# A change to a kernel

A Trainium2 kernel in raw Bass. Each change is traced through the code before it is run; then its result is given, and at the end why.

## The inputs

From the reference program:

~~~python
kernel_name = 'mk_gnn_preln_d2_gnn_r32_e559c8'
~~~

The reference program's inputs, by name, type and shape:

~~~text
x: float32 [512, 1024]
src: int32 [8192]
dst: int32 [8192]
edge_weight: float32 [8192]
L0_gnn_W_hh: float32 [2048, 1024]
L0_gnn_b_hh: float32 [1024]
L0_gnn_W_oo: float32 [2048, 1024]
L0_gnn_b_oo: float32 [1024]
L0_gnn_W_ho: float32 [2048, 1024]
L0_gnn_b_ho: float32 [1024]
L0_gnn_W_a: float32 [1024, 1]
L0_gnn_b_a: float32 [1]
L0_gnn_W_hn: float32 [2048, 1024]
L0_gnn_b_hn: float32 [1024]
L0_gnn_W_on: float32 [2048, 1024]
L0_gnn_b_on: float32 [1024]
L1_gnn_W: float32 [1024, 1024]
L1_gnn_b: float32 [1024]
~~~

## The kernel

This version passes the check below. Parts that the changes do not touch are left out, as marked.

~~~python
from contextlib import ExitStack
import concourse.bass as bass
from concourse import mybir
from concourse.alu_op_type import AluOpType as ALU
# ... lines 5 to 15 stand in the diff
    first = 16
# ... lines 17 to 23 left out
        self.eng, self.sem, self.n = eng, sem, 0
# ... lines 25 to 28 left out
def build(nc, x, src, dst, edge_w, W_hh, b_hh, W_oo, b_oo, W_ho, b_ho, W_a, b_a, W_hn, b_hn, W_on, b_on,
          W_1, b_1, out):
    N, D = x.shape
    E = src.shape[0]
    B, K, T = N // P, D // P, E // P
    H = D // 2
    CT = 8
    NC = T // CT
    CE = CT * P
    RUNS = tile_order(T)
    TE = T - TILE_HH
    kind_of = lambda i: 0 if i < T - TILE_OO else 1
    kinds = [(W_ho, b_ho), (W_oo, b_oo)]
    UNITS = 2 * len(kinds)
    C_TOP = K * UNITS
    C_HH = C_TOP + 2 * K
    C_BOT = C_HH + 2 * K
    C_L1 = C_BOT + 2 * K
    C_END = C_L1 + K
    def chunk_rows(c):
        if c < C_TOP:
            u, k = c // K, c % K
            w, row = kinds[u // 2][0], (u % 2) * D + k * P
        elif C_HH <= c < C_BOT:
            w, row = W_hh, (c - C_HH) * P
        elif c < C_L1:
            bottom = c >= C_BOT
            q, k = (c - (C_BOT if bottom else C_TOP)) // K, c % K
            w, row = (W_hn if bool(q) != bottom else W_on), bottom * D + k * P
        else:
            w, row = W_1, (c - C_L1) * P
# ... lines 60 to 66 stand in the diff
                n *= d
            at = place[0] if over is None else over
            t = nc.alloc_sbuf_tensor_at(name, shape, dt, offset=at)
            if over is None:
                place[0] += (n + 31) // 32 * 32
                assert place[0] <= nc.sbuf_usable_end, (name, place[0])
            return t, at
        def sem(name):
# ... lines 75 to 84 stand in the diff
        pair_size = 2 * (3 + 1) * N * 2
# ... lines 86 to 120 stand in the diff
        w_col, at = sb("w_col", [P, T, 4], BF16)
        part16, _ = sb("part16", [P, T], BF16)
        rest, _ = sb("rest", [P, T], F32, over=at)
        at_w = at
        logit, at = sb("logit", [P, T], F32)
        ex, _ = sb("ex", [P, T], F32, over=at)
        lb, _ = sb("lb", [P, T], F32)
        lifted, _ = sb("lifted", [P, 2, 32], F32)
        liftT, _ = sb("liftT", [P, 2, 32], F32)
        me, _ = sb("me", [P, T], F32, over=at_w + T * 4)
        ba_rep, _ = sb("ba_rep", [P, 1], F32)
        ones_f, _ = sb("ones_f", [P, 1], F32)
        nhalf, _ = sb("nhalf", [P, B], F32)
        stats, _ = sb("stats", [P, B, 2, 6], F32)
# ... lines 135 to 141 stand in the diff
        wsum, _ = sb("wsum", [P, B], F32)
        w_out, _ = sb("w_out", [P, B], F32)
        f_dst, _ = sb("f_dst", [P, B], F32)
        f_src, _ = sb("f_src", [P, B], F32)
        rden, _ = sb("rden", [P, B], F32)
        mx, _ = sb("mx", [P, B], F32)
        mrest, _ = sb("mrest", [P, B], F32)
        mpart, _ = sb("mpart", [P, B, 3], BF16)
        table = [[nc.dram_tensor(f"table{k}{s}", [N, D], F32, kind="Internal").ap() for s in range(2)]
# ... lines 151 to 163 stand in the diff
        consts = sem("consts"); own = sem("dve_step"); consts2 = sem("pool_consts_own")
        idsf_ready = sem("idsf_ready"); idsT_ready = sem("idsT_ready"); ids_ready = sem("ids_ready")
# ... lines 166 to 172 stand in the diff
        wsum_ready = sem("wsum_ready"); wdeg_ready = sem("wdeg_ready"); fac_ready = sem("fac_ready")
        mpart_ready = sem("mpart_ready"); me_done = sem("me_done"); arg_ready = sem("arg_ready"); ex_ready = sem("ex_ready")
        adjT_hi_done = sem("adjT_hi_done"); adjT_lo_done = sem("adjT_lo_done")
# ... lines 176 to 182 stand in the diff
        def bank_ready(eng, unit, j):
# ... lines 184 to 189 left out
            elif unit == TOP:
                if j in (1, 7):
                    eng.wait_ge(chunk_used, first + (2 * K if j == 1 else K))
                else:
                    eng.wait_ge(bank_done, before + (j - 1 if j > 1 else 6))
            elif j == (3 if unit == HH else 7):
# ... lines 196 to 210 stand in the diff
        block = ctx.enter_context(nc.Block())
        AB = ((0, 0), (0, 1), (1, 0))
        fT, wS, hn, adjT = (fT_hi, fT_lo), (w_hi, w_lo), (hn_hi, hn_lo), (adjT_hi, adjT_lo)
        @block.sync
        def _(sp):
            for b in range(B):
                sp.dma_start(xf[:, b, :], x[b * P:(b + 1) * P, :]).then_inc(x_in[b], 16)
            for a, arr in enumerate((src, dst, edge_w)):
                tgt = ids_row[:, a, :] if a < 2 else ids_rowf[:, a, :]
# ... lines 220 to 240 stand in the diff
                    e = 8 * u + j
# ... lines 242 to 278 stand in the diff
            pool.iota(node_no[:, :], [[1, N]], base=0, channel_multiplier=0,
# ... lines 280 to 289 left out
            def power(n, dst_t, src_t, ready, done):
                pool.wait_ge(ready, n)
# ... lines 292 to 338 stand in the diff
                pool.wait_ge(adj_done, T // 2 + pair - (RING - 1))
# ... lines 340 to 345 left out
        def _(act):
            def dst_rep_load(c):
                i0 = c * CT
                for p0, t0, n in RUNS:
# ... lines 350 to 360 stand in the diff
                act.activation(xf[:, b, :], xf[:, b, :], ACT.Relu).then_inc(h_ready, 1)
            hi(1)
            for f in range(K):
# ... lines 364 to 415 stand in the diff
                if first_pair + pair >= RING:
# ... lines 417 to 423 left out
                part = pick_src[slot][:, tiles[0]:2, :]
# ... lines 425 to 437 left out
            for pair in range(EARLY, T // 2):
                pick(pair, (1,), T // 2)
                if pair % CT == CT - 1:
                    act.wait_ge(h_back, 16)
                    b = pair // CT
                    act.activation(hn_hi[:, b, :], hf[:, b, :], ACT.Copy).then_inc(hn_hi_done, 1)
# ... lines 444 to 479 stand in the diff
            def norm_stats(blocks, arrived=None):
                for b in blocks:
                    if arrived is not None:
                        dve.wait_ge(arrived[b], 16)
                    for n in range(2):
                        ins = dve.bn_stats(stats[:, b, n, :], xf[:, b, n * H:(n + 1) * H])
# ... lines 486 to 500 stand in the diff
                                  ALU.mult).then_inc(h_pre, 1)
# ... lines 502 to 532 left out
            for f in range(K):
                dve.wait_ge(fT_hi_done, f + 1)
                dve.tensor_tensor(fT_lo[:, f, :], bank[f][:, :], fT_hi[:, f, :].bitcast(F32), ALU.subtract
# ... lines 536 to 543 stand in the diff
                dve.wait_ge(edge_done, min(z, TE))
                if c == NC - 1:
                    dve.wait_ge(hh_logits, TILE_HH)
                step(dve.tensor_scalar(lb[:, a:z], logit[:, a:z], ba_rep[:, 0:1], None, ALU.add))
                step(dve.tensor_scalar(lifted[:, c % 2, 0:CT], lb[:, a:z], BIG, None, ALU.add))
                if c >= 2:
                    dve.wait_ge(lift_out, 16 * 4 * (c - 1))
                dve.transpose(liftT[:, c % 2, :], lifted[:, c % 2, :]).then_inc(lift_ready, 1)
            def chunk_max(c):
                dve.wait_ge(lift_in, 16 * (c + 1))
# ... lines 554 to 560 stand in the diff
                dve.wait_ge(bias_in[kind % 2], 16 * (kind // 2 + 1))
# ... lines 562 to 600 stand in the diff
                    bank_ready(dve, TOP, j)
                    dve.tensor_tensor(xf[:, m, n * H:(n + 1) * H], bank[j][:, :],
                                      bias[:, 0 if m < BLOCK_H else 1, n * H:(n + 1) * H], ALU.add).then_inc(evac, 1)
            def low_of_edges(side):
                for g in range(K // 2):
                    dve.wait_ge(hh_hi_done, side * (K // 2) + g + 1)
# ... lines 607 to 640 stand in the diff
                if first_pair + pair >= RING:
                    dve.wait_ge(adj_done, first_pair + pair - (RING - 1))
                lo_b, hi_b = dve.snap((word >> (4 * k)) & 3), dve.snap((word >> (4 * k + 2)) & 3)
                with dve.Fori(lo_b, hi_b + 1) as b:
                    for r in range(2):
                        t = pair * 2 + r
                        dve.scalar_tensor_tensor(pick_dst[slot][:, r, :, bass.ds(b * P, P)],
                                                 node_no[:, None, bass.ds(b * P, P)].broadcast_to([P, 3, P]),
                                                 ids_f[:, 1, t:t + 1], parts[:, :, t:t + 1].broadcast_to([P, 3, P]),
# ... lines 650 to 665 stand in the diff
# ... lines 666 to 675 left out
            for b in range(B):
# ... lines 677 to 683 stand in the diff
            step(dve.tensor_scalar(deg_out[:, :], sums[:, :, 0], 1.0, None, ALU.max))
            step(dve.tensor_reduce(mrest[:, :], sums[:, :, 1:4], AX.X, ALU.add))
            step(dve.tensor_scalar(mrest[:, :], mrest[:, :], TINY, None, ALU.max))
            dve.tensor_tensor(w_out[:, :], mrest[:, :], deg_out[:, :], ALU.mult).then_inc(wdeg_ready, 1)
            dve.wait_ge(fac_ready, 1)
            for b in range(B):
# ... lines 690 to 696 stand in the diff
# ... lines 697 to 709 left out
            for b in range(B):
                dve.tensor_scalar(adj[:, b, :], bank[b][:, :], rden[:, b:b + 1], None, ALU.mult).then_inc(adj_ready, 1)
            def low_of(dst_t, s, psum, hi_t, hi_sem, hi_n, done):
                dve.wait_ge(hi_sem, hi_n)
# ... lines 714 to 728 stand in the diff
                for n in range(2):
                    j, a, z = 2 * m + n, n * H, (n + 1) * H
# ... lines 731 to 743 left out
            def second_h_lo(m):
                dve.wait_ge(hn_hi_done, B + m + 1)
                dve.scalar_tensor_tensor(hn_lo[:, m, :], hf[:, m, :], 0.0, hn_hi[:, m, :].bitcast(F32), ALU.max,
# ... lines 747 to 754 stand in the diff
                root(m)
# ... lines 756 to 776 stand in the diff
# ... lines 777 to 815 left out
            for k in range(K):
                chunk(C_TOP + k, k, k % 4, range(2, 8), 8 * UNITS - 8)
            for k in range(K):
# ... lines 819 to 825 stand in the diff
                    else:
                        pe.wait_ge(hh_lo_done, g + 1)
                    for i in range(2):
# ... lines 829 to 835 stand in the diff
            for k in range(2 * K):
                if k == K - 2:
                    transpose_edges(1)
                side = k // K
# ... lines 840 to 896 left out
# ... lines 897 to 903 stand in the diff
# ... lines 904 to 968 left out
~~~

## The check

Each version is built for the chip and then run in the instruction-level simulator with its race detector on. The run must end, and the outputs must be finite and agree with the reference within bounds. A version can fail by a data race, a semaphore race, a deadlock, NaN or inf, wrong values, a read of memory that it has not written, or a refusal by the build. The simulator fills memory that was never written with NaN and refuses most reads of bytes that still belong to an earlier tile.

## Change 1, to the kernel above

~~~diff
--- before.py
+++ after.py
@@ -5,11 +5,13 @@
 ACT = mybir.ActivationFunctionType
 AX = mybir.AxisListType
 F32, F32R, BF16, F16 = mybir.dt.float32, mybir.dt.float32r, mybir.dt.bfloat16, mybir.dt.float16
-F8, I32 = mybir.dt.float8e4, mybir.dt.int32
+F8, U8, I32 = mybir.dt.float8e4, mybir.dt.uint8, mybir.dt.int32
 P = 128
 EPS = 1e-5
 TINY = 1e-30
 BIG = float(2 ** 20)
+MARK = 64.0
+MARK_F8 = 2.0
 TILE_HH, TILE_OO = 2, 12
 BLOCK_H = 1
 def tile_order(T):
@@ -60,7 +62,7 @@
         return w[row:row + P, :]
     with ExitStack() as ctx:
         place = [(nc.sbuf_base + 31) // 32 * 32]
-        size = {F32: 4, F32R: 4, I32: 4, BF16: 2, F16: 2, F8: 1}
+        size = {F32: 4, F32R: 4, I32: 4, BF16: 2, F16: 2, U8: 1}
         def sb(name, shape, dt, over=None):
             n = size[dt]
             for d in shape[1:]:
@@ -75,10 +77,14 @@
             return ctx.enter_context(nc.semaphore(name))
         banks = ctx.enter_context(nc.psum_tensor("banks", [P, 8 * H], F32))
         bank = [banks[:, i * H:(i + 1) * H] for i in range(8)]
-        xf, _ = sb("xf", [P, B, D], F32)
+        xf, at = sb("xf", [P, B, D], F32)
+        STAGE = 8
+        stage, _ = sb("stage", [P, STAGE, H], F32, over=at)
         fT_hi, _ = sb("fT_hi", [P, K, N], F32R)
         fT_lo, _ = sb("fT_lo", [P, K, N], F32R)
-        w_raw, _ = sb("w_raw", [P, 2, D], F32)
+        SLOTS = 4
+        w_raw, at = sb("w_raw", [P, SLOTS, D], F32)
+        out_stage, _ = sb("out_stage", [P, 8, H], F32, over=at)
         w_hi, at = sb("w_hi", [P, 4, D], F32R)
         w_lo, _ = sb("w_lo", [P, 4, D], F32R)
         RING = 4
@@ -86,35 +92,35 @@
         pick_dst = [sb(f"pick_dst{r}", [P, 2, 3, N], BF16, over=at + r * pair_size)[0] for r in range(RING)]
         pick_src = [sb(f"pick_src{r}", [P, 2, N], BF16, over=at + r * pair_size + 2 * 3 * N * 2)[0]
                     for r in range(RING)]
-        member, at = sb("member", [P, B, E], BF16)
+        member, at = sb("member", [P, B, E], U8)
         hn_hi, _ = sb("hn_hi", [P, B, D], F32R, over=at)
         hn_lo, _ = sb("hn_lo", [P, B, D], F32R, over=at + B * D * 4)
         hf, _ = sb("hf", [P, B, D], F32, over=at + 2 * B * D * 4)
         adjwT, _ = sb("adjwT", [P, B, N], F32, over=at + 3 * B * D * 4)
-        ROWS = 6
-        rows, at = sb("rows", [P, ROWS, D], F32)
-        dst_rep, _ = sb("dst_rep", [P, ROWS, CE], I32, over=at)
-        adjT_hi, _ = sb("adjT_hi", [P, B, N], F32R, over=at)
-        adjT_lo, _ = sb("adjT_lo", [P, B, N], F32R, over=at + B * N * 4)
-        stage, at = sb("stage", [P, 4, H], F32)
-        h_edge, _ = sb("h_edge", [P, TILE_HH, D], F32, over=at)
+        ROWS, REPS = 5, 6
+        rows, at = sb("rows", [P, ROWS, 2, D], F32)
+        dst_rep, _ = sb("dst_rep", [P, REPS, CE], I32, over=at)
+        adjT_hi, _ = sb("adjT_hi", [P, B, N], F32R, over=at + ROWS * 2 * D * 4 - 2 * B * N * 4)
+        adjT_lo, _ = sb("adjT_lo", [P, B, N], F32R, over=at + ROWS * 2 * D * 4 - B * N * 4)
+        h_edge, at = sb("h_edge", [P, 2, TILE_HH, D], F32)
         adj, _ = sb("adj", [P, B, N], F32, over=at)
         wa_rep, _ = sb("wa_rep", [P, D], F32)
         bias, at = sb("bias", [P, 2, D], F32)
-        masked, _ = sb("masked", [P, CE], BF16, over=at + D * 4)
+        masked, _ = sb("masked", [P, CE], U8)
         lift, at = sb("lift", [P, CE], F32)
+        tally, _ = sb("tally", [P, E // 2], U8, over=at)
         ids_row, _ = sb("ids_row", [T, 2, P], I32, over=at)
         ids_rowf, _ = sb("ids_rowf", [T, 3, P], F32, over=at + 2 * P * 4)
-        e_part, at = sb("e_part", [P, 3, T], F32)
-        pair_row, _ = sb("pair_row", [1, 3, T // 2], F32, over=at)
-        nibble, _ = sb("nibble", [1, T // 8, 4], F32, over=at + 3 * T // 2 * 4)
+        e_part, at_e = sb("e_part", [P, 3, T], F32)
+        pair_row, _ = sb("pair_row", [1, 3, T // 2], F32, over=at_e)
+        nibble, _ = sb("nibble", [1, T // 8, 4], F32, over=at_e + 3 * T // 2 * 4)
         ident, _ = sb("ident", [P, P], F32)
         node_no, _ = sb("node_no", [P, N], F16)
         zeros, _ = sb("zeros", [P, P], BF16)
         ids_f, _ = sb("ids_f", [P, 3, T], F32)
         ids_i, _ = sb("ids_i", [P, 2, T], I32)
         node_id, _ = sb("node_id", [P, B], F32)
-        w_part, _ = sb("w_part", [P, 3, T], F32)
+        w_part, _ = sb("w_part", [P, 3, T], F32, over=at_e)
         pair_end, _ = sb("pair_end", [P, T], BF16)
         tile_lo, _ = sb("tile_lo", [T, 2], F32)
         pair_word, _ = sb("pair_word", [1, T // 8], I32)
@@ -135,7 +141,7 @@
         mv, _ = sb("mv", [P, B, 2], F32)
         veps, _ = sb("veps", [P, B], F32)
         rstd, _ = sb("rstd", [P, B], F32)
-        count, _ = sb("count", [P, B, NC], F32)
+        count, _ = sb("count", [P, B, 2], F32)
         cmax, _ = sb("cmax", [P, B, NC], F32)
         deg_in, _ = sb("deg_in", [P, B], F32)
         deg_out, _ = sb("deg_out", [P, B], F32)
@@ -151,13 +157,13 @@
                  for k in range(3)]
         h_row = nc.dram_tensor("h_row", [N, D], F32, kind="Internal").ap()
         lift_row = nc.dram_tensor("lift_row", [NC, CT, P], F32, kind="Internal").ap()
-        h_out = sem("h_out"); hh_in = [sem(f"hh_in{r}") for r in range(TILE_HH)]; hhT_ready = sem("hhT_ready"); hh_hi_done = sem("hh_hi_done"); hh_lo_done = sem("hh_lo_done"); hh_logits = sem("hh_logits"); h_back = sem("h_back")
+        h_out = sem("h_out"); hh_in = [[sem(f"hh_in{side}{r}") for r in range(TILE_HH)] for side in range(2)]; hhT_ready = sem("hhT_ready"); hh_hi_done = sem("hh_hi_done"); hh_lo_done = sem("hh_lo_done"); hh_logits = sem("hh_logits"); h_back = sem("h_back")
         words_ready = sem("words_ready"); x_in = [sem(f"x_in{b}") for b in range(B)]
         ids_in = sem("ids_in"); wa_in = sem("wa_in")
-        dst_in = [sem(f"dst_in{s}") for s in range(ROWS)]
+        dst_in = [sem(f"dst_in{s}") for s in range(REPS)]
         bias_in = [sem(f"bias_in{s}") for s in range(2)]
-        w_in = [sem(f"w_in{s}") for s in range(2)]
-        stored = [sem(f"stored{s}") for s in range(4)]
+        w_in = [sem(f"w_in{s}") for s in range(SLOTS)]
+        stored = [sem(f"stored{s}") for s in range(STAGE)]
         row_in = [sem(f"row_in{s}") for s in range(ROWS)]
         hi_done = sem("hi_done"); lo_done = sem("lo_done"); chunk_used = sem("chunk_used")
         bank_done = sem("bank_done"); evac = sem("evac")
@@ -166,7 +172,7 @@
         var_ready = sem("var_ready"); rstd_ready = sem("rstd_ready")
         h_pre = sem("h_pre"); h_ready = sem("h_ready"); hT_ready = sem("hT_ready")
         fT_hi_done = sem("fT_hi_done"); fT_lo_done = sem("fT_lo_done")
-        member_done = sem("member_done"); edge_done = sem("edge_done")
+        member_done = sem("member_done"); count_done = sem("count_done"); edge_done = sem("edge_done")
         lift_ready = sem("lift_ready"); lift_out = sem("lift_out"); lift_in = sem("lift_in"); max_done = sem("max_done")
         pair_ready = sem("pair_ready"); odd_ready = sem("odd_ready"); even_ready = sem("even_ready"); own_act = sem("act_step"); adj_done = sem("adj_done"); adj_full = sem("adj_full")
         adj_ready = sem("adj_ready"); adjT_done = sem("adjT_done"); adjwT_ready = sem("adjwT_ready")
@@ -176,7 +182,7 @@
         hn_hi_done = sem("hn_hi_done"); hn_lo_done = sem("hn_lo_done")
         z_done = sem("z_done"); x_again = sem("x_again")
         x2_step = sem("x2_step"); t_ready = sem("t_ready"); out_ready = sem("out_ready")
-        out_stored = [sem(f"out_stored{s}") for s in range(4)]
+        out_stored = sem("out_stored")
         TOP, HH, BOT, L1 = UNITS, UNITS + 1, UNITS + 2, UNITS + 3
         first_chunk = {TOP: C_TOP, HH: C_HH, BOT: C_BOT, L1: C_L1}
         done_before = {TOP: 7 * UNITS, HH: 7 * UNITS + 6, BOT: 7 * UNITS + 9, L1: 7 * UNITS + 15}
@@ -196,15 +202,32 @@
                 eng.wait_ge(chunk_used, first + (2 * K if unit == HH else K))
             else:
                 eng.wait_ge(bank_done, before + j + 1)
-        MIX = 34
+        MIX = 48
+        EDGES_BY = [0] * C_BOT
+        for c in range(20, C_BOT):
+            if c < 28:
+                n = 2 * (c - 19)
+            elif c < 36:
+                n = 16 + min(2 * (c - 27), 13 + (c - 34))
+            elif c < C_HH:
+                n = 30 + min(c - 35, 10)
+            else:
+                n = min(40 + (c - C_HH + 1) // 2, MIX)
+            EDGES_BY[c] = n
+        LIFT_AFTER = (24, 28, 33, 38, 46, C_HH + 15)
+        SEND_AFTER = (26, 30, 34, 40, 47, C_HH + 15)
+        FETCH_AFTER = (27, 31, 36, 42, C_HH, C_HH + 15)
+        MAX_AFTER = (29, 34, 38, 45, C_HH + 8)
         def pairs_after(i):
-            return range(i, i + 1) if i < TE - MIX - 1 else range(i, T // 2)
+            return range(2 * i, 2 * i + 2) if i < TE - MIX - 1 else range(2 * i, T // 2)
+        SP_LIFT = 6
         def send_lift(eng, c):
             eng.wait_ge(lift_ready, c + 1)
             for a in range(0, P, 32):
                 eng.dma_start(lift_row[c, :, a:a + 32], liftT[a:a + CT, c % 2, :]).then_inc(lift_out, 16)
         def fetch_lift(eng, c):
             eng.wait_ge(lift_out, 16 * 4 * (c + 1))
+            eng.wait_ge(count_done, 2 * B)
             if c >= 1:
                 eng.wait_ge(max_done, B * c)
             eng.dma_start(lift[:, :], lift_row[c].rearrange("t p -> (t p)").partition_broadcast(P)).then_inc(lift_in, 16)
@@ -220,21 +243,21 @@
                 for i0, t0, n in RUNS:
                     sp.dma_start(tgt[i0:i0 + n], arr[t0 * P:(t0 + n) * P].rearrange("(t p) -> t p", p=P)).then_inc(ids_in, 16)
             def load(c):
-                if c >= 2:
-                    sp.wait_ge(lo_done, c - 1)
-                sp.dma_start(w_raw[:, c % 2, :], chunk_rows(c)).then_inc(w_in[c % 2], 16)
+                if c >= SLOTS:
+                    sp.wait_ge(lo_done, c - SLOTS + 1)
+                sp.dma_start(w_raw[:, c % SLOTS, :], chunk_rows(c)).then_inc(w_in[c % SLOTS], 16)
             def load_bias(n, vec):
                 sp.dma_start(bias[:, n % 2, :], vec.partition_broadcast(P)).then_inc(bias_in[n % 2], 16)
-            load(0)
-            load(1)
+            LEAD = 7
+            for c in range(SLOTS):
+                load(c)
             sp.dma_start(wa_rep[:, :], W_a.rearrange("d o -> (d o)").partition_broadcast(P)).then_inc(wa_in, 16)
             sp.dma_start(ba_rep[:, :], b_a.partition_broadcast(P)).then_inc(wa_in, 16)
             load_bias(0, b_ho)
             load_bias(1, b_oo)
-            for c in range(2, K + 6):
-                if c == K:
-                    sp.wait_ge(h_ready, B)
-                    sp.dma_start(h_row.rearrange("(b p) d -> p b d", p=P), xf[:, :, :]).then_inc(h_out, 16)
+            sp.wait_ge(h_ready, B)
+            sp.dma_start(h_row.rearrange("(b p) d -> p b d", p=P), xf[:, :, :]).then_inc(h_out, 16)
+            for c in range(SLOTS, K + LEAD):
                 load(c)
             for u in range(UNITS):
                 for j in range(8):
@@ -242,37 +265,35 @@
                     sp.wait_ge(evac, e + 1)
                     m, n = j // 2, j % 2
                     sp.dma_start(table[u // 2][u % 2][m * P:(m + 1) * P, n * H:(n + 1) * H],
-                                 stage[:, e % 4, :]).then_inc(stored[e % 4], 16)
+                                 stage[:, e % STAGE, :]).then_inc(stored[e % STAGE], 16)
                 if u % 2 == 1:
                     load_bias(2 + u // 2, (b_hn, b_on)[u // 2])
-                for c in range(K * (u + 1) + 6, K * (u + 2) + 6):
+                for c in range(K * (u + 1) + LEAD, K * (u + 2) + LEAD):
                     load(c)
-            for c in range(C_TOP + 6 + K, C_HH + 6):
+            for c in range(C_TOP + LEAD + K, C_HH + LEAD):
                 load(c)
             sp.wait_ge(evac, 8 * UNITS + 8)
             load_bias(4, b_hh)
-            for c in range(C_HH + 6, C_BOT + 2):
+            for c in range(C_HH + LEAD, C_BOT + SLOTS):
                 load(c)
-            fetch_lift(sp, 3)
-            for c in range(4, NC):
+            for c in range(SP_LIFT, NC):
                 send_lift(sp, c)
                 fetch_lift(sp, c)
             sp.wait_ge(me_done, 1)
             load_bias(5, b_1)
             sp.dma_start(hf[:, :, :], h_row.rearrange("(b p) d -> p b d", p=P)).then_inc(h_back, 16)
             sp.wait_ge(hn_lo_done, B)
-            for c in range(C_BOT + 2, C_BOT + 6):
+            for c in range(C_BOT + SLOTS, C_BOT + K):
                 load(c)
             for b in range(B):
                 sp.dma_start(hf[:, b, :], x[b * P:(b + 1) * P, :]).then_inc(x_again, 16)
-            for c in range(C_BOT + 6, C_END):
+            for c in range(C_BOT + K, C_END):
                 load(c)
             for j in range(8):
                 m, n = j // 2, j % 2
                 sp.wait_ge(out_ready, j + 1)
-                sp.dma_start(out[m * P:(m + 1) * P, n * H:(n + 1) * H], stage[:, j % 4, :]).then_inc(out_stored[j % 4], 16)
-            for s in range(4):
-                sp.wait_ge(out_stored[s], 32)
+                sp.dma_start(out[m * P:(m + 1) * P, n * H:(n + 1) * H], out_stage[:, j, :]).then_inc(out_stored, 16)
+            sp.wait_ge(out_stored, 16 * 8)
         @block.gpsimd
         def _(pool):
             pool.memset(ident[:, :], 0.0).then_inc(consts2, 1)
@@ -292,47 +313,29 @@
                 pool.tensor_tensor(dst_t[:, :], src_t[:, :], nhalf[:, :], ALU.pow).then_inc(done, 1)
             power(1, rstd, veps, var_ready, rstd_ready)
             pool.wait_ge(ids_ready, 1)
-            def fetch_src(i, kind, s, lap):
-                pool.indirect_dma_start(out=rows[:, s, :], out_offset=None, in_=table[kind][0],
-                                        in_offset=bass.IndirectOffsetOnAxis(ap=ids_i[:, 0, i:i + 1], axis=0)
-                                        ).then_inc(row_in[s], 16)
-            def add_dst(i, kind, s, lap):
-                pool.wait_ge(row_in[s], lap * 32 + 16)
-                pool.indirect_dma_start(out=rows[:, s, :], out_offset=None, in_=table[kind][1],
-                                        in_offset=bass.IndirectOffsetOnAxis(ap=ids_i[:, 1, i:i + 1], axis=0),
-                                        compute_op=ALU.add).then_inc(row_in[s], 16)
+            def fetch(i):
+                kind, slot = kind_of(i), i % ROWS
+                if i >= ROWS:
+                    pool.wait_ge(edge_done, i - ROWS + 1)
+                for side in range(2):
+                    pool.indirect_dma_start(out=rows[:, slot, side, :], out_offset=None, in_=table[kind][side],
+                                            in_offset=bass.IndirectOffsetOnAxis(ap=ids_i[:, side, i:i + 1], axis=0)
+                                            ).then_inc(row_in[slot], 16)
             def tables_stored(kind):
-                for s in range(4):
-                    pool.wait_ge(stored[s], 16 * 4 * (kind + 1))
-            tables_stored(0)
-            AHEAD = 3
-            def step(i):
-                j = i + AHEAD
-                if j < TE:
-                    if kind_of(j) != kind_of(j - 1):
-                        tables_stored(kind_of(j))
-                    if j >= ROWS:
-                        pool.wait_ge(edge_done, j - ROWS + 1)
-                    fetch_src(j, kind_of(j), j % ROWS, j // ROWS)
-                add_dst(i, kind_of(i), i % ROWS, i // ROWS)
-            for i in range(AHEAD):
-                fetch_src(i, 0, i, 0)
-            def fetch_h(side):
+                for s in range(STAGE):
+                    pool.wait_ge(stored[s], 16 * 2 * (kind + 1))
+            pool.wait_ge(h_out, 16)
+            for side in range(2):
                 for r in range(TILE_HH):
                     i = TE + r
-                    pool.indirect_dma_start(out=h_edge[:, r, :], out_offset=None, in_=h_row,
+                    pool.indirect_dma_start(out=h_edge[:, side, r, :], out_offset=None, in_=h_row,
                                             in_offset=bass.IndirectOffsetOnAxis(ap=ids_i[:, side, i:i + 1], axis=0)
-                                            ).then_inc(hh_in[r], 16)
+                                            ).then_inc(hh_in[side][r], 16)
+            tables_stored(0)
             for i in range(TE):
-                if i == 22:
-                    for s in range(4):
-                        pool.wait_ge(stored[s], 2 * 16 * UNITS)
-                    pool.wait_ge(h_out, 16)
-                    fetch_h(0)
-                if i == 29:
-                    pool.wait_ge(hhT_ready, K // 2)
-                    fetch_h(1)
-                step(i)
+                if i and kind_of(i) != kind_of(i - 1):
+                    tables_stored(kind_of(i))
+                fetch(i)
             power(1, f_dst, wsum, wsum_ready, fac_ready)
             power(1, f_src, w_out, wdeg_ready, fac_ready)
             for pair in range(T // 2):
@@ -350,11 +353,13 @@
                     a, z = max(i0, p0), min(i0 + CT, p0 + n)
                     if a < z:
                         t = t0 + a - p0
-                        act.dma_start(dst_rep[:, c % ROWS, (a - i0) * P:(z - i0) * P],
-                                      dst[t * P:(t + z - a) * P].partition_broadcast(P)).then_inc(dst_in[c % ROWS], 16)
+                        act.dma_start(dst_rep[:, c % REPS, (a - i0) * P:(z - i0) * P],
+                                      dst[t * P:(t + z - a) * P].partition_broadcast(P)).then_inc(dst_in[c % REPS], 16)
             def hi(c):
-                act.wait_ge(w_in[c % 2], 16 * (c // 2 + 1))
-                act.activation(w_hi[:, c, :], w_raw[:, c % 2, :], ACT.Copy).then_inc(hi_done, 1)
+                act.wait_ge(w_in[c % SLOTS], 16 * (c // SLOTS + 1))
+                if c >= 4:
+                    act.wait_ge(chunk_used, c - 3)
+                act.activation(w_hi[:, c % 4, :], w_raw[:, c % SLOTS, :], ACT.Copy).then_inc(hi_done, 1)
             hi(0)
             for b in range(B):
                 act.wait_ge(h_pre, b + 1)
@@ -364,52 +369,52 @@
                 act.wait_ge(hT_ready, f + 1)
                 act.activation(fT_hi[:, f, :], bank[f][:, :], ACT.Copy).then_inc(fT_hi_done, 1)
             hi(2)
-            for c in range(ROWS):
+            for c in range(REPS):
                 dst_rep_load(c)
             hi(3)
-            def hi_quad(c0, lap):
-                for r in range(4):
-                    act.wait_ge(w_in[r % 2], lap * 32 + 16 * (r // 2 + 1))
-                    act.wait_ge(chunk_used, c0 + (r - 3))
-                    act.activation(w_hi[:, r, :], w_raw[:, r % 2, :], ACT.Copy).then_inc(hi_done, 1)
             def evacuate(u):
+                if u == 0:
+                    act.wait_ge(h_out, 16)
                 for j in range(8):
                     e = 8 * u + j
                     bank_ready(act, u, j)
-                    if e >= 4:
-                        act.wait_ge(stored[e % 4], 16 * (e // 4))
-                    act.activation(stage[:, e % 4, :], bank[j][:, :], ACT.Copy).then_inc(evac, 1)
-            for u in range(UNITS):
-                with act.Fori(2 * u + 1, 2 * u + 3) as q:
-                    hi_quad(q * 4, q)
-                if u == 0:
-                    for c in range(ROWS, NC):
-                        act.wait_ge(member_done, c - ROWS + 1)
-                        dst_rep_load(c)
-                if u % 2 == 0:
-                    evacuate(u)
-            send_lift(act, 0)
-            with act.Fori(2 * UNITS + 1, 2 * UNITS + 3) as q:
-                hi_quad(q * 4, q)
-            fetch_lift(act, 0)
-            send_lift(act, 1)
-            hi_quad(C_HH - 4, C_HH // 4 - 1)
+                    if e >= STAGE:
+                        act.wait_ge(stored[e % STAGE], 16 * (e // STAGE))
+                    act.activation(stage[:, e % STAGE, :], bank[j][:, :], ACT.Copy).then_inc(evac, 1)
+            def count_nodes(half, b):
+                act.wait_ge(member_done, (half + 1) * NC // 2)
+                if half or b:
+                    act.wait_ge(count_done, half * B + b)
+                act.activation(tally[:, :], member[:, b, half * (E // 2):(half + 1) * (E // 2)], ACT.Copy,
+                               accum_out=count[:, b, half:half + 1]).then_inc(count_done, 1)
             def high_of_edges(side):
                 for g in range(K // 2):
                     act.wait_ge(hhT_ready, side * (K // 2) + g + 1)
                     act.activation(fT_hi[:, 2 * g:2 * g + 2, side * 2 * P:(side + 1) * 2 * P],
                                    bank[4 + g].rearrange("p (f e) -> p f e", f=2), ACT.Copy).then_inc(hh_hi_done, 1)
-            hi_quad(C_HH, C_HH // 4)
-            act.wait_ge(chunk_used, C_HH)
-            high_of_edges(0)
-            hi_quad(C_HH + 4, C_HH // 4 + 1)
-            high_of_edges(1)
-            fetch_lift(act, 1)
-            send_lift(act, 2)
-            with act.Fori(C_HH // 4 + 2, C_HH // 4 + 4) as q:
-                hi_quad(q * 4, q)
-            fetch_lift(act, 2)
-            send_lift(act, 3)
+            sends = {after: c for c, after in enumerate(SEND_AFTER)}
+            fetches = {after: c for c, after in enumerate(FETCH_AFTER)}
+            for c in range(4, C_BOT):
+                if c == C_HH + 4:
+                    act.wait_ge(chunk_used, C_HH)
+                    high_of_edges(0)
+                if c == C_HH + 8:
+                    high_of_edges(1)
+                hi(c)
+                if c == 11:
+                    for r in range(REPS, NC):
+                        act.wait_ge(member_done, r - REPS + 1)
+                        dst_rep_load(r)
+                if c in (11, 27):
+                    evacuate((c - 11) // K)
+                if c in (15, 16, 17, 18):
+                    count_nodes(0, c - 15)
+                if c in (20, 21, 22, 23):
+                    count_nodes(1, c - 20)
+                if c in sends:
+                    send_lift(act, sends[c])
+                if c in fetches:
+                    fetch_lift(act, fetches[c])
             mine = [0]
             def pick(pair, tiles, first_pair):
                 slot = pair % RING
@@ -444,36 +449,39 @@
             for s in range(B):
                 act.wait_ge(adjT_done, B + s + 1)
                 act.activation(adjT_hi[:, s, :], bank[4 + s][:, :], ACT.Copy).then_inc(adjT_hi_done, 1)
-            hi_quad(C_BOT, C_BOT // 4)
+            for c in range(C_BOT, C_BOT + 4):
+                hi(c)
             for f in range(K):
                 act.wait_ge(z_done, f + 1)
                 act.activation(fT_hi[:, f, :], bank[f][:, :], ACT.Copy).then_inc(fT_hi_done, 1)
             act.wait_ge(adjwT_ready, B)
             for s in range(B):
                 act.activation(adjT_hi[:, s, :], adjwT[:, s, :], ACT.Copy).then_inc(adjT_hi_done, 1)
-            with act.Fori(C_BOT // 4 + 1, C_L1 // 4) as q:
-                hi_quad(q * 4, q)
+            for c in range(C_BOT + 4, C_L1):
+                hi(c)
             for b in range(B):
                 act.wait_ge(h_pre, B + b + 1)
                 act.activation(hn_hi[:, b, :], hf[:, b, :], ACT.Relu).then_inc(hn_hi_done, 1)
-            hi_quad(C_L1, C_L1 // 4)
+            for c in range(C_L1, C_L1 + 4):
+                hi(c)
             for f in range(K):
                 act.wait_ge(z_done, K + f + 1)
                 act.activation(fT_hi[:, f, :], bank[f][:, :], ACT.Copy).then_inc(fT_hi_done, 1)
-            hi_quad(C_L1 + 4, C_L1 // 4 + 1)
+            for c in range(C_L1 + 4, C_END):
+                hi(c)
         @block.vector
         def _(dve):
             step = Step(dve, own)
             def build_member(c, b):
                 if b == 0:
-                    dve.wait_ge(dst_in[c % ROWS], 16 * dst_loads(c))
-                ins = dve.tensor_scalar(member[:, b, c * CE:(c + 1) * CE], dst_rep[:, c % ROWS, :],
-                                        node_id[:, b:b + 1], 0.0, ALU.is_equal, ALU.add, accum_out=count[:, b, c:c + 1])
+                    dve.wait_ge(dst_in[c % REPS], 16 * dst_loads(c))
+                ins = dve.tensor_scalar(member[:, b, c * CE:(c + 1) * CE], dst_rep[:, c % REPS, :],
+                                        node_id[:, b:b + 1], MARK, ALU.is_equal, ALU.mult)
                 if b == B - 1:
                     ins.then_inc(member_done, 1)
             def dst_loads(c):
                 total = 0
-                for cc in range(c % ROWS, c + 1, ROWS):
+                for cc in range(c % REPS, c + 1, REPS):
                     for p0, t0, n in RUNS:
                         total += max(cc * CT, p0) < min(cc * CT + CT, p0 + n)
                 return total
@@ -486,15 +494,15 @@
                     step(ins)
                     ins = dve.bn_aggr(mv[:, b, :], stats[:, b, :, :])
                     step(ins)
-            def lo(c0, r, pe_free):
-                dve.wait_ge(hi_done, c0 + (r + 1))
-                if pe_free:
-                    dve.wait_ge(chunk_used, c0 + (r - 3))
-                dve.tensor_tensor(w_lo[:, r, :], w_raw[:, r % 2, :], w_hi[:, r, :].bitcast(F32), ALU.subtract
+            def lo(c):
+                dve.wait_ge(hi_done, c + 1)
+                if c >= 4:
+                    dve.wait_ge(chunk_used, c - 3)
+                dve.tensor_tensor(w_lo[:, c % 4, :], w_raw[:, c % SLOTS, :], w_hi[:, c % 4, :].bitcast(F32), ALU.subtract
                                   ).then_inc(lo_done, 1)
             norm_stats(range(B), x_in)
             dve.tensor_scalar(veps[:, :], mv[:, :, 1], EPS, None, ALU.add).then_inc(var_ready, 1)
-            lo(0, 0, False)
+            lo(0)
             dve.wait_ge(rstd_ready, 1)
             for b in range(B):
                 dve.tensor_scalar(xf[:, b, :], xf[:, b, :], mv[:, b, 0:1], rstd[:, b:b + 1], ALU.subtract,
@@ -536,8 +544,9 @@
                                   ).then_inc(fT_lo_done, 1)
             def edge(i):
                 r = i % ROWS
-                dve.wait_ge(row_in[r], i // ROWS * 32 + 32)
-                dve.scalar_tensor_tensor(rows[:, r, :], rows[:, r, :], 0.0, wa_rep[:, :], ALU.max, ALU.mult,
+                dve.wait_ge(row_in[r], (i // ROWS + 1) * 32)
+                step(dve.tensor_tensor(rows[:, r, 0, :], rows[:, r, 0, :], rows[:, r, 1, :], ALU.add))
+                dve.scalar_tensor_tensor(rows[:, r, 0, :], rows[:, r, 0, :], 0.0, wa_rep[:, :], ALU.max, ALU.mult,
                                          accum_out=logit[:, i:i + 1]).then_inc(edge_done, 1)
             def lift_chunk(c):
                 a, z = c * CT, (c + 1) * CT
@@ -554,7 +563,7 @@
                 for b in range(B):
                     if c or b:
                         dve.wait_ge(max_done, B * c + b)
-                    dve.tensor_tensor_reduce(masked[:, :], lift[:, :], member[:, b, c * CE:(c + 1) * CE], 1.0, 0.0,
+                    dve.tensor_tensor_reduce(masked[:, :], lift[:, :], member[:, b, c * CE:(c + 1) * CE], 1.0 / MARK, 0.0,
                                              ALU.mult, ALU.max, cmax[:, b, c:c + 1]).then_inc(max_done, 1)
             def evacuate(u):
                 kind = u // 2
@@ -562,39 +571,18 @@
                 for j in range(8):
                     e = 8 * u + j
                     bank_ready(dve, u, j)
-                    dve.wait_ge(stored[e % 4], 16 * (e // 4))
+                    dve.wait_ge(stored[e % STAGE], 16 * (e // STAGE))
                     n = j % 2
-                    dve.tensor_tensor(stage[:, e % 4, :], bank[j][:, :], bias[:, kind % 2, n * H:(n + 1) * H],
+                    dve.tensor_tensor(stage[:, e % STAGE, :], bank[j][:, :], bias[:, kind % 2, n * H:(n + 1) * H],
                                       ALU.add).then_inc(evac, 1)
-            for r in range(1, 4):
-                lo(0, r, False)
+            for c in range(1, 4):
+                lo(c)
             split3(w_part, ids_f[:, 2, :], T)
             dve.memset(w_col[:, :, 0:1], 1.0)
             step(dve.tensor_copy(w_col[:, :, 1:4], w_part.rearrange("p k t -> p t k")))
             step(dve.memset(lifted[:, :, :], 0.0))
             dve.wait_ge(words_ready, 1)
             dve.wait_ge(wa_in, 32)
-            for u in range(UNITS + 1):
-                if u < 2:
-                    for c in range(8 * u + 4, 8 * u + 12):
-                        lo(c // 4 * 4, c % 4, True)
-                        for part in (2 * (c - 4), 2 * (c - 4) + 1):
-                            build_member(part // B, part % B)
-                else:
-                    for c in range(8 * u + 4, 8 * u + 12):
-                        lo(c // 4 * 4, c % 4, True)
-                        edge(c - 8 * u - 4 + 8 * (u - 2))
-                if u < UNITS and u % 2 == 1:
-                    evacuate(u)
-                if u == 1:
-                    dve.wait_ge(member_done, NC)
-                    step(dve.tensor_reduce(deg_in[:, :], count[:, :, :], AX.X, ALU.add))
-                if u >= 2:
-                    lift_chunk(u - 2)
-            at_edge = 8 * (UNITS - 1)
-            dve.wait_ge(bias_in[1], 32)
-            dve.wait_ge(bias_in[0], 32)
-            dve.wait_ge(h_out, 16)
             def keep_top(banks):
                 for j in banks:
                     m, n = j // 2, j % 2
@@ -607,34 +595,46 @@
                     part = (slice(None), slice(2 * g, 2 * g + 2), slice(side * 2 * P, (side + 1) * 2 * P))
                     dve.tensor_tensor(fT_lo[part], bank[4 + g].rearrange("p (f e) -> p f e", f=2),
                                       fT_hi[part].bitcast(F32), ALU.subtract).then_inc(hh_lo_done, 1)
-            def lo_and_edges(c0, i):
-                for r in range(4):
-                    lo(c0, r, True)
-                    if r % 2 == 1:
-                        edge(i + r // 2)
-            keep_top(range(2, 8))
-            lo_and_edges(C_HH - 4, at_edge)
-            for r in range(4):
-                lo(C_HH, r, True)
-            keep_top(range(2))
-            low_of_edges(0)
-            chunk_max(0)
-            edge(at_edge + 2)
-            edge(at_edge + 3)
-            lo_and_edges(C_HH + 4, at_edge + 4)
-            low_of_edges(1)
-            lo_and_edges(C_HH + 8, at_edge + 6)
-            lift_chunk(3)
-            chunk_max(1)
-            lo_and_edges(C_HH + 12, at_edge + 8)
+            lifts = {after: c for c, after in enumerate(LIFT_AFTER)}
+            maxes = {after: c for c, after in enumerate(MAX_AFTER)}
+            done = 0
+            for c in range(4, C_BOT):
+                lo(c)
+                if c < 20:
+                    for part in (2 * (c - 4), 2 * (c - 4) + 1):
+                        build_member(part // B, part % B)
+                for i in range(done, EDGES_BY[c]):
+                    edge(i)
+                done = max(done, EDGES_BY[c])
+                if c == 19:
+                    evacuate(1)
+                if c == 35:
+                    evacuate(3)
+                    dve.wait_ge(count_done, 2 * B)
+                    step(dve.tensor_reduce(deg_in[:, :], count[:, :, :], AX.X, ALU.add))
+                if c == C_TOP + 11:
+                    dve.wait_ge(bias_in[1], 32)
+                    dve.wait_ge(bias_in[0], 32)
+                    for s in range(STAGE):
+                        dve.wait_ge(stored[s], 16 * UNITS)
+                    keep_top(range(2, 8))
+                if c == C_HH + 3:
+                    keep_top(range(2))
+                    low_of_edges(0)
+                if c == C_HH + 7:
+                    low_of_edges(1)
+                if c in lifts:
+                    lift_chunk(lifts[c])
+                if c in maxes:
+                    chunk_max(maxes[c])
             dve.wait_ge(bias_in[0], 48)
             for r in range(TILE_HH):
                 for n in range(2):
                     bank_ready(dve, HH, 2 * r + n)
-                    ins = dve.tensor_tensor(h_edge[:, r, n * H:(n + 1) * H], bank[2 * r + n][:, :],
+                    ins = dve.tensor_tensor(h_edge[:, 0, r, n * H:(n + 1) * H], bank[2 * r + n][:, :],
                                             bias[:, 0, n * H:(n + 1) * H], ALU.add)
                 step(ins)
-                dve.scalar_tensor_tensor(h_edge[:, r, :], h_edge[:, r, :], 0.0, wa_rep[:, :], ALU.max, ALU.mult,
+                dve.scalar_tensor_tensor(h_edge[:, 0, r, :], h_edge[:, 0, r, :], 0.0, wa_rep[:, :], ALU.max, ALU.mult,
                                          accum_out=logit[:, TE + r:TE + r + 1]).then_inc(hh_logits, 1)
             def spread(word, pair, parts, first_pair):
                 k, slot = pair % 4, pair % RING
@@ -650,16 +650,15 @@
                                                  ALU.is_equal, ALU.mult)
                 dve.memset(pair_end[:, first_pair + pair:first_pair + pair + 1], 0.0).then_inc(pair_ready, 1)
             words = [dve.value_load(pair_word[0:1, q:q + 1], min_val=0, max_val=16 ** 4 - 1) for q in range(T // 8)]
+            chunk_max(5)
             for t in range(MIX, TE):
                 edge(t)
                 if t % CT == CT - 1 or t == TE - 1:
                     lift_chunk(t // CT)
                 for pair in pairs_after(t - MIX):
                     spread(words[pair // 4], pair, w_part, 0)
-                if t in (MIX + 1, MIX + 4):
-                    chunk_max(2 + (t - MIX) // 4)
-                elif t > MIX + 4 and t % CT == 3:
-                    chunk_max((t - CT) // CT)
+                if t == TE - 2:
+                    chunk_max(6)
             chunk_max(7)
             dve.wait_ge(max_done, B * NC)
             step(dve.tensor_reduce(mx[:, :], cmax[:, :, :], AX.X, ALU.max))
@@ -677,7 +676,7 @@
                 ins = dve.tensor_reduce(wsum[:, b:b + 1], bank[b][:, :], AX.X, ALU.add)
             step(ins)
             step(dve.tensor_scalar(wsum[:, :], wsum[:, :], TINY, None, ALU.max))
-            step(dve.tensor_scalar(deg_in[:, :], deg_in[:, :], 1.0, None, ALU.max))
+            step(dve.tensor_scalar(deg_in[:, :], deg_in[:, :], 1.0 / MARK, 1.0, ALU.mult, ALU.max))
             step(dve.tensor_tensor(mrest[:, :], wsum[:, :], deg_in[:, :], ALU.mult))
             dve.tensor_copy(wsum[:, :], mrest[:, :]).then_inc(wsum_ready, 1)
             sums = bank[4][:, 0:4 * B].rearrange("p (b k) -> p b k", k=4)
@@ -690,7 +689,7 @@
                 dve.tensor_scalar(adj[:, b, :], bank[b][:, :], f_dst[:, b:b + 1], None, ALU.mult).then_inc(adj_ready, 1)
             dve.wait_ge(me_done, 1)
             step(dve.tensor_reduce(me[:, :], bank[5][:, 0:3 * T].rearrange("p (t k) -> p t k", k=3), AX.X, ALU.add))
-            step(dve.tensor_scalar(rest[:, :], me[:, :], -BIG, None, ALU.add))
+            step(dve.tensor_scalar(rest[:, :], me[:, :], 1.0 / MARK_F8, -BIG, ALU.mult, ALU.add))
             dve.tensor_tensor(me[:, :], rest[:, :], lb[:, :], ALU.subtract).then_inc(arg_ready, 1)
             dve.wait_ge(ex_ready, 1)
             split3(e_part, ex[:, :], T)
@@ -714,15 +713,14 @@
                 dve.tensor_tensor(dst_t[:, s, :], psum, hi_t[:, s, :].bitcast(F32), ALU.subtract).then_inc(done, 1)
             for s in range(B):
                 low_of(adjT_lo, s, bank[4 + s][:, :], adjT_hi, adjT_hi_done, s + 1, adjT_lo_done)
-            for r in range(4):
-                lo(C_BOT, r, True)
+            for c in range(C_BOT, C_BOT + 4):
+                lo(c)
             for f in range(K):
                 low_of(fT_lo, f, bank[f][:, :], fT_hi, fT_hi_done, K + f + 1, fT_lo_done)
             for s in range(B):
                 low_of(adjT_lo, s, adjwT[:, s, :], adjT_hi, adjT_hi_done, B + s + 1, adjT_lo_done)
-            with dve.Fori(C_BOT // 4 + 1, C_L1 // 4 - 1) as q:
-                for r in range(4):
-                    lo(q * 4, r, True)
+            for c in range(C_BOT + 4, C_L1 - 4):
+                lo(c)
             dve.wait_ge(x_again, 16 * B)
             dve.wait_ge(fac_ready, 2)
             def second_x(m):
@@ -747,8 +745,8 @@
                                          ALU.subtract).then_inc(hn_lo_done, 1)
             second_x(0)
             root(0)
-            for r in range(4):
-                lo(C_L1 - 4, r, True)
+            for c in range(C_L1 - 4, C_L1):
+                lo(c)
             second_h(0)
             for m in range(1, B):
                 second_x(m)
@@ -756,21 +754,19 @@
                 second_h_lo(m - 1)
                 second_h(m)
             second_h_lo(B - 1)
-            for r in range(4):
-                lo(C_L1, r, True)
+            for c in range(C_L1, C_L1 + 4):
+                lo(c)
             for f in range(K):
                 low_of(fT_lo, f, bank[f][:, :], fT_hi, fT_hi_done, 2 * K + f + 1, fT_lo_done)
-            for r in range(4):
-                lo(C_L1 + 4, r, True)
+            for c in range(C_L1 + 4, C_END):
+                lo(c)
             dve.wait_ge(bias_in[1], 48)
             for j in range(8):
                 m, n = j // 2, j % 2
                 a, z = n * H, (n + 1) * H
                 bank_ready(dve, L1, j)
-                if j >= 4:
-                    dve.wait_ge(out_stored[j % 4], 16)
-                step(dve.tensor_tensor(stage[:, j % 4, :], bank[j][:, :], bias[:, 1, a:z], ALU.add))
-                dve.scalar_tensor_tensor(stage[:, j % 4, :], stage[:, j % 4, :], 0.0, xf[:, m, a:z], ALU.max,
+                step(dve.tensor_tensor(out_stage[:, j, :], bank[j][:, :], bias[:, 1, a:z], ALU.add))
+                dve.scalar_tensor_tensor(out_stage[:, j, :], out_stage[:, j, :], 0.0, xf[:, m, a:z], ALU.max,
                                          ALU.add).then_inc(out_ready, 1)
         @block.tensor
         def _(pe):
@@ -819,7 +815,7 @@
                 chunk(C_TOP + K + k, k, k % 4, range(2), 8 * UNITS - 8)
             def transpose_edges(side):
                 for r in range(TILE_HH):
-                    pe.wait_ge(hh_in[r], 16 * (side + 1))
+                    pe.wait_ge(hh_in[side][r], 16)
                 for g in range(K // 2):
                     if side == 0:
                         pe.wait_ge(evac, 8 * UNITS + g + 3)
@@ -829,7 +825,7 @@
                         for r in range(TILE_HH):
                             f = 2 * g + i
                             ins = pe.transpose(bank[4 + g][:, (2 * i + r) * P:(2 * i + r + 1) * P],
-                                               h_edge[:, r, f * P:(f + 1) * P], ident[:, :])
+                                               h_edge[:, side, r, f * P:(f + 1) * P], ident[:, :])
                     ins.then_inc(hhT_ready, 1)
             transpose_edges(0)
             pe.wait_ge(evac, 8 * UNITS + 8)
@@ -897,7 +893,7 @@
             pe.wait_ge(mpart_ready, 1)
             for t in range(T):
                 for b in range(B):
-                    ins = pe.matmul(bank[5][:, 3 * t:3 * t + 3], member[:, b, t * P:(t + 1) * P], mpart[:, b, :],
+                    ins = pe.matmul(bank[5][:, 3 * t:3 * t + 3], member[:, b, t * P:(t + 1) * P].bitcast(F8), mpart[:, b, :],
                                     start=(b == 0), stop=(b == B - 1))
             ins.then_inc(me_done, 1)
             pe.wait_ge(arg_ready, 1)
~~~

### Trace

**Step 1. The hunks in order.**
- Names: `U8`, `MARK = 64.0` and `MARK_F8 = 2.0` are added.
- `size` gains U8 and loses F8.
- `stage` has 8 slots over `xf`. `w_raw` has 4 slots, with `out_stage` over it.
- `member` is U8. `rows` is [5,2,D], `dst_rep` has 6 slots, `adjT_*` moves to the tail of `rows`, `h_edge` has two sides with `adj` over it, `masked` is U8 with its own bytes, `tally` lies over `lift`, `w_part` lies over `e_part`, and `count` is [B,2].
- Semaphores: `hh_in` per side, `REPS`, `SLOTS`, `STAGE`, `count_done`, a single `out_stored`.
- Schedule tables: `MIX`, `EDGES_BY`, `LIFT/SEND/FETCH/MAX_AFTER`, `pairs_after`, and a `count_done` wait in `fetch_lift`.
- sync: load lead, store slots, lifts from 6 up, output. gpsimd: two plain gathers per tile.
- scalar: unrolled `hi`, `count_nodes`, sends and fetches. vector: `lo`, U8 members, an explicit add in `edge`, the new loop. tensor: `h_edge` side, `bitcast(F8)`.

**Step 2. Sizes.** Eight banks of H fp32 fill 16 KiB, so H=512, D=1024, K=8. Eight output pieces give B=4, N=512. `chunk_max(7)` gives NC=8, T=64, E=8192. So TE=62, UNITS=4, C_TOP=32, C_HH=48, C_BOT=64, C_L1=80, C_END=88.

**Step 3. Space.** xf to fT_lo 49152; w_raw 65536; w_hi and w_lo 98304; member (4·8192) 131072; rows 172032; h_edge 188416; wa_rep 192512; bias 200704; masked 201728; lift 205824; e_part 206592; ident to zeros 208384; ids_f and ids_i 209664; node_id to pair_word 209888; w_col and part16 210528; logit to liftT 211552; the remaining small ones end at 212416. That is 160 bytes above the passing version, against 208 KiB = 212992. It fits if at most 576 bytes of that are reserved; the value of `sbuf_base` is not printed.

**Step 4. Overlays past `member`.** `hf` is at `at + 2*B*D*4`, 32768, exactly where `rows` starts. So `hf` is rows bytes 0..16384, `adjwT` 16384..24576, `adjT_hi` 24576..32768 and `adjT_lo` up to 40960. They are disjoint. Can the `hf` load hit live rows? `sp.wait_ge(me_done, 1)` follows `mpart_ready`, which follows every `edge`. `hn_hi` and `hn_lo` cover `member`, and are written after `h_back`, itself after `me_done`. Closed.

**Step 5. `dst_rep` under `rows`.** dst_rep is 24576 bytes, rows slots 0 to 2. `fetch(0)` follows `tables_stored(0)`, `stored[s] >= 32`, which needs unit 1's stores. Those need vector `evacuate(1)` at c==19, after the last `build_member`. Ordered.

**Step 6. `stage` over `xf`.** Unit 0's evacuation waits `h_out, 16`, and the PE's transposes of xf precede `bank_done`. The vector's unit 1 waits `stored[e % STAGE] >= 16`, so it follows. `keep_top` writes xf after `stored[s] >= 64`: four stores per slot, 4·16=64. The removed `h_out` wait is covered through that chain.

**Step 7. `w_raw` and `out_stage`.** `load(c)` waits `lo_done >= c-3`, so `lo(c-4)` is done, and with it `hi(c-4)`. `out_stage` is written after `lo(87)`, which waited `hi_done 88`. No loads remain by then.

**Step 8. Members as bytes.** `is_equal, mult` by 64 writes byte 0x40. Read as e4m3 (bias 7) that is exponent 8, mantissa 0, so 2.0, matching `MARK_F8`. `rest = me * 0.5 - BIG` is right. In `chunk_max`, lift·64·(1/64) is exact. `masked` as U8 cannot hold about 2^20, but it is never read; bf16 could not hold it exactly either, so `cmax` comes from the fp32 stream. Fp8 stationary beside bf16 moving: the Trainium skill does not forbid it.

**Step 9. Counts.** The scalar sums bytes of 64 into fp32 `count`, and `1/MARK` then max 1 restores the degree. `count_nodes(0)` at c=15 waits `member_done 4`, reached at vector c=11; `count_nodes(1)` at 20 waits 8, reached at c=19. `tally` is 4096 bytes, as `lift` is; `fetch_lift` waits `count_done 8` before writing there. The vector dropped its own `member_done` wait, and the Trainium skill (VectorE) says a same-engine read after write needs a semaphore. `chunk_max` waits `lift_in`, whose DMA followed `count_done`, which followed `member_done 8`. That closes it.

**Step 10. `w_part` over `pair_row` and `nibble`.** `split3(w_part…)` comes before `dve.wait_ge(words_ready, 1)`. Does another engine still read nibble? The printed sync, scalar and gpsimd parts hold no such work; the word code is in left-out lines, apparently on the vector queue before the split. `e_part` is written after pass one, whose `spread` is the only printed reader of w_part.

**Step 11. Edges.** `fetch(i)` posts 32 to `row_in[i%5]`; `edge(i)` waits `(i//5+1)*32`, and reuse waits `edge_done i-4`. The add is stepped before the in-place reduction. EDGES_BY: c=20 gives 2, 28 gives 18, 33 gives 28, 38 gives 33, 46 gives 40, 63 gives 48. The lifts need 8, 16, 24, 32, 40, 48 at 24, 28, 33, 38, 46, 63; all are met. Kind 1 starts at tile 52, while the loop reaches 47, and unit 3 is evacuated at c=35.

**Step 12. Lift cycle.** Chunk c: lift, send, fetch, max at 24/26/27/29, 28/30/31/34, 33/34/36/38, 38/40/42/45, 46/47/48/56. `fetch_lift(1)` at 31 needs max_done 4 from 29; fetch 4 at 48 needs 16 from 45. Chunk 5 goes at 63 and `chunk_max(5)` before the tail. Could send 6 on sync mix with send 5 on `lift_out`? `lift_chunk(6)` follows `chunk_max(5)`, whose `lift_in` followed `lift_out 384`. Then lift 6 at t=55, max 6 at 60, lift 7 at 61. It drains.

**Step 13. Load and HH order.** `load(14)` needs lo(10) only, before unit 0's stores; `load(22)` needs lo(18), `load(30)` lo(26), `load(54)` lo(50), before the wait for evac 40 at c=51. High side 0 comes before hi(52), and low side 0 after lo(51). Transposes of side 1 come after chunk 53; high side 1 before hi(56), low after lo(55). No cycle. `hh_in[side][r]` gets 16 once. `adj` covers only h_edge side 0, dead by then.

**Step 14. Tail.** `pairs_after`: i=0..12 gives pairs 0..25, and i=13 gives 26..31, so all 32 once. The final `out_stored` wait of 128 equals eight stores.

**Step 15. Weighing.** No fault stands. The riskiest new access is `member.bitcast(F8)` against bf16 `mpart`, closed in value by `1.0 / MARK_F8`; the riskiest order is `chunk_max` reading `member`, closed by `eng.wait_ge(count_done, 2 * B)`. What remains open is the tight space and the hidden word code. The forecast is a pass.

Verdict before the run: it passes the check (chance of passing: 77 in 100).

### Result

The version passed the check. It also gave the right result on a Trainium2 chip.

## Why change 1 passed

A near version read memory that it had not written, or went out of bounds:

~~~text
RuntimeError: Attempt to read data for sbuf tensor bias_77 (id: 34) accessed memory that's potentially conflicting with
  - masked_78 (line 71, 
~~~

From that version to this one:

~~~diff
--- before.py
+++ after.py
@@ -107,12 +107,12 @@
         wa_rep, _ = sb("wa_rep", [P, D], F32)
         bias, at = sb("bias", [P, 2, D], F32)
-        masked, _ = sb("masked", [P, CE], BF16, over=at + D * 4)
+        masked, _ = sb("masked", [P, CE], U8)
         lift, at = sb("lift", [P, CE], F32)
         tally, _ = sb("tally", [P, E // 2], U8, over=at)
         ids_row, _ = sb("ids_row", [T, 2, P], I32, over=at)
         ids_rowf, _ = sb("ids_rowf", [T, 3, P], F32, over=at + 2 * P * 4)
-        e_part, at = sb("e_part", [P, 3, T], F32)
-        pair_row, _ = sb("pair_row", [1, 3, T // 2], F32, over=at)
-        nibble, _ = sb("nibble", [1, T // 8, 4], F32, over=at + 3 * T // 2 * 4)
+        e_part, at_e = sb("e_part", [P, 3, T], F32)
+        pair_row, _ = sb("pair_row", [1, 3, T // 2], F32, over=at_e)
+        nibble, _ = sb("nibble", [1, T // 8, 4], F32, over=at_e + 3 * T // 2 * 4)
         ident, _ = sb("ident", [P, P], F32)
         node_no, _ = sb("node_no", [P, N], F16)
@@ -121,5 +121,5 @@
         ids_i, _ = sb("ids_i", [P, 2, T], I32)
         node_id, _ = sb("node_id", [P, B], F32)
-        w_part, _ = sb("w_part", [P, 3, T], F32)
+        w_part, _ = sb("w_part", [P, 3, T], F32, over=at_e)
         pair_end, _ = sb("pair_end", [P, T], BF16)
         tile_lo, _ = sb("tile_lo", [T, 2], F32)
~~~

The easiest place to break was the scratch output of `chunk_max`. The change pulls the maxima forward: MAX_AFTER starts at 29, so `chunk_max(0)` and `chunk_max(1)` (34) run before `evacuate(3)` at c==35. That evacuation has kind 1 and reads `bias[:, kind % 2, ...]`, slot 1.

In the near version `masked` was BF16 at `over=at + D * 4`, the first 2048 bytes of that same slot. The message names just this pair: a read of `bias` meeting bytes of `masked`. The reader is likely `evacuate(3)`, the first vector read of slot 1 after a maximum; the message does not name the instruction.

The line that keeps this version right is `masked, _ = sb("masked", [P, CE], U8)`: 1024 bytes of its own. Its narrow values do no harm, since no printed line reads `masked`; `cmax` is the result used.

The kernel before the change had the same overlay and passed by order: `chunk_max(0)` followed `keep_top(range(2, 8))`, the last printed use of slot 1 until `load_bias(5, b_1)`, which waits `me_done`.

The rule, from the message and the stated check: bytes that another tile has overwritten may not be read as the first tile until they are written through it again; the simulator refuses most such reads.

The trace in hindsight. The forecast was right, but no step decided the bias question. Step 1 records `masked` "with its own bytes" and step 12 lists the maxima at 29 and 34; neither sets them against `evacuate(3)` at 35.

Step 10 is false in "the only printed reader of w_part": `step(dve.tensor_copy(w_col[:, :, 1:4], w_part.rearrange("p k t -> p t k")))` reads it too, harmlessly, before pass one.

The other numbers recount, 212416 and 160 bytes among them. Step 3 left `sbuf_base` open and step 10 guessed where the word code sits; the result shows that neither does harm in this run, and the same holds for the fp8 member against bf16 `mpart` in step 8, which also gave the right result on the chip.

To carry over. When a schedule change moves an instruction earlier, check every buffer it writes, unread scratch included, for overlays whose other tile still has reads to come at the new place.
